# A change to a kernel

A Trainium2 kernel in raw Bass. Each change is traced through the code before it is run; then its result is given, and at the end why.

## The inputs

The reference program's inputs, by name, type and shape:

~~~text
x: float32 [3125, 128]
src: int32 [100000]
dst: int32 [100000]
edge_type_8: int32 [100000]
edge_weight1: float32 [100000, 1]
L0_gnn_W1l: float32 [128, 128]
L0_gnn_b1: float32 [128]
L0_gnn_W1r: float32 [128, 128]
L0_gnn_W2l: float32 [128, 128]
L0_gnn_b2: float32 [128]
L0_gnn_W2r: float32 [128, 128]
L1_gnn_q_w0: float32 [128, 128]
L1_gnn_q_b0: float32 [128]
L1_gnn_k_w0: float32 [128, 128]
L1_gnn_k_b0: float32 [128]
L1_gnn_v_w0: float32 [128, 128]
L1_gnn_v_b0: float32 [128]
L1_gnn_s_w0: float32 [128, 128]
L1_gnn_s_b0: float32 [128]
L1_gnn_q_w1: float32 [128, 128]
L1_gnn_q_b1: float32 [128]
L1_gnn_k_w1: float32 [128, 128]
L1_gnn_k_b1: float32 [128]
L1_gnn_v_w1: float32 [128, 128]
L1_gnn_v_b1: float32 [128]
L1_gnn_s_w1: float32 [128, 128]
L1_gnn_s_b1: float32 [128]
L2_gnn_Wq: float32 [128, 128]
L2_gnn_bq: float32 [128]
L2_gnn_Wk: float32 [128, 128]
L2_gnn_bk: float32 [128]
L2_gnn_Wv: float32 [128, 128]
L2_gnn_bv: float32 [128]
L2_gnn_Wo: float32 [128, 128]
L2_gnn_bo: float32 [128]
L2_gnn_edge_bias: float32 [8, 8]
L2_gnn_W1: float32 [128, 128]
L2_gnn_b1: float32 [128]
L2_gnn_W2: float32 [128, 128]
L2_gnn_b2: float32 [128]
L2_gnn_g1: float32 [128]
L2_gnn_be1: float32 [128]
L2_gnn_g2: float32 [128]
L2_gnn_be2: float32 [128]
L3_gnn_W1: float32 [128, 128]
L3_gnn_b1: float32 [128]
L3_gnn_W2: float32 [128, 128]
L3_gnn_b2: float32 [128]
~~~

## The kernel

This version passes the check below. Parts that the changes do not touch are left out, as marked.

~~~python
from contextlib import ExitStack
import concourse.bass as bass
from concourse import mybir
F32 = mybir.dt.float32
BF16 = mybir.dt.bfloat16
F8 = mybir.dt.float8e4
I32 = mybir.dt.int32
U8 = mybir.dt.uint8
ALU = mybir.AluOpType
ACT = mybir.ActivationFunctionType
AX = mybir.AxisListType
P = 128
N = 3125
E = 100000
D = 128
HEADS = 8
CH = D // HEADS
TYPES = 8
NB = 25
WIN = 2
NX = N // NB
NP = P
NODES = NP * NB
EVEN = 112
GROUP = 14
GROUPS = 56
RING = 3
OUT = 2
LOOPS = GROUPS // RING
# ... lines 30 to 35 left out
MAKE = 3
# ... lines 37 to 42 stand in the diff
STEPS = GROUP * GROUPS
# ... lines 44 to 48 left out
AW = D + 2 * HEADS
# ... lines 50 to 80 left out
BLOCKS = [(b, min(b + PER_BANK, NB)) for b in range(0, NB, PER_BANK)]
NBLK = len(BLOCKS)
PIECE = NB // PIECES
QBUF = 3
LINEAR = 6
# ... lines 86 to 89 left out
SUM, ATT, MAX = "sum", "att", "max"
KINDS = [SUM, SUM, ATT, ATT, ATT, MAX, MAX]
PASSES = len(KINDS)
# ... lines 93 to 104 left out
def in_stages(phase, after=0):
# ... lines 106 to 110 left out
def out_last(phase, after=0):
# ... lines 112 to 116 left out
def ordered(phase, order, after=0):
# ... lines 118 to 136 left out
def gnn_kernel(nc, A):
    JOB, TAKEN, BY_VECTOR = job_plan()
    MARK = {}
    NORM = {}
    def job_end(name, b):
        first, n = JOB[name, b]
        return TAKEN[first + n - 1]
    ctx = ExitStack()
    with ctx:
        def sb(name, shape, dt=F32):
            return ctx.enter_context(nc.sbuf_tensor(name, shape, dt))
        def sem(name):
            return ctx.enter_context(nc.semaphore(name))
        def dram(name, shape, dt=F32):
            return nc.dram_tensor(name, shape, dt, kind="Internal").ap()
        table = {k: dram(f"table{k}", [NODES, 2 * D if KINDS[k] == ATT else D]) for k in range(PASSES)
# ... lines 153 to 158 left out
        bias_rows = dram("bias_rows", [BIASES * D])
        sources = dram("sources", [PICKED, P])
# ... lines 161 to 166 stand in the diff
        window = arena[:, WINDOW_AT:WINDOW_AT + 2 * QROWS * D].rearrange("p (s r f) -> p s r f", s=2, r=QROWS)
        ring_plain = arena[:, 0:RING * GROUP * D].rearrange("p (s j w) -> p s j w", s=RING, j=GROUP)
# ... lines 169 to 171 left out
        out_att = outs[:, :].rearrange("p (s j w) -> p s j w", s=OUT, j=GROUP)
        work = sb("work", [P, 8192])
        XR = sb("XR", [P, NB, D])
        H = sb("H", [P, NB, D])
        KEEP = sb("KEEP", [P, NB * D])
        src_i = sb("src_i", [P, STEPS], I32)
        dst_i = sb("dst_i", [P, STEPS], I32)
        flags = sb("flags", [P, GROUPS, GROUP + 1])
        bias = sb("bias", [P, STEPS, HEADS])
# ... lines 181 to 199 left out
        parts3 = arena[:, TABLE_AT:TABLE_AT + 3 * NB * D // 2].bitcast(BF16).rearrange(
            "p (a i f) -> p a i f", a=3, f=D)
# ... lines 202 to 207 stand in the diff
        unsorted_i = sb("unsorted_i", [P, 1], I32)
        slow_i = sb("slow_i", [P, 1], I32)
# ... lines 210 to 213 left out
        before = sb("before", [P, 1], I32)
# ... lines 215 to 219 left out
        tails = sb("tails", [P, 3, D])
        contT = sb("contT", [P, P])
        contF = sb("contF", [P, P])
        head = sb("head", [P, AW])
# ... lines 224 to 242 left out
        LD = sb("LD", [P, 2, HEADS, GROUP + 1])
# ... lines 244 to 264 left out
        bias_flat = bias[:, :, :].rearrange("p t h -> p (t h)")
# ... lines 266 to 269 left out
        LOW_AT = NB * P + STEPS
# ... lines 271 to 279 stand in the diff
        type_i = work[:, 6 * STEPS:7 * STEPS].bitcast(I32)
        hot_ty = work[:, NB * P + STEPS:NB * P + STEPS + GROUP * TYPES].rearrange("p (j k) -> p j k", k=TYPES)
        bias_k = work[:, NB * P + STEPS + GROUP * TYPES:MORE_AT].rearrange(
            "p (j h k) -> p j h k", k=TYPES, h=HEADS)
        REST_AT = 2 * NB * D + PER_BANK * D
# ... lines 285 to 290 stand in the diff
        hots_made = [flat[:, 0:MAKE * HOT].bitcast(BF16).rearrange("p (u i e) -> p u i e", u=MAKE, e=P)
                     for flat in (bias_flat, work)]
# ... lines 293 to 342 left out
        node_part = ua_flat[:, 256:256 + NB]
# ... lines 344 to 349 stand in the diff
            return count_sets[b % 2 if k == 0 else b % 3].bitcast(BF16).rearrange("p (t c) -> p t c", t=NB)
        def by_edge(a):
            return a.rearrange("p (f t) -> p t f", t=GROUP + 1)[:, 1:GROUP + 1, :]
        def column(a, t):
            return a.rearrange("p (f t) -> p f t", t=GROUP + 1)[:, :, t]
        banks_ps = ctx.enter_context(nc.psum_tensor("banks_ps", [P, 4 * 512], F32))
        bank = [banks_ps[:, b * 512:(b + 1) * 512] for b in range(4)]
# ... lines 357 to 361 left out
        msg = banks_ps[:, 0:GS]
# ... lines 363 to 366 left out
        def product_ps(k, b):
# ... lines 368 to 374 stand in the diff
        s_weights = sem("weights_loaded")
        s_parts = sem("bias_parts_laid")
        s_const = sem("constants_made")
        s_zero = sem("constants_cleared")
        s_before = sem("before_loaded")
        s_flagT = sem("flags_transposed")
        s_vec = sem("vec_done")
# ... lines 382 to 403 left out
        s_on = sem("carried_on")
# ... lines 405 to 407 left out
        s_att = sem("att_steps")
        s_weigh = sem("weights_exped")
        s_rows = sem("att_rows_laid")
        s_hot = sem("hots_made")
        s_hist = sem("hist_groups")
        s_bias = sem("bias_steps")
# ... lines 414 to 416 left out
        s_kvq = [sem(f"kvq_stored{i}") for i in range(QBUF)]
# ... lines 418 to 451 left out
# ... lines 452 to 461 stand in the diff
# ... lines 462 to 477 left out
        def source_loads(k, g):
            return 16 * ((GROUPS - PICK_FROM) // 2 * sum(bool(made(j)) for j in range(k)) + (g - PICK_FROM) // 2 + 1)
        land_count = {}
# ... lines 481 to 487 stand in the diff
        def window_landed(k, span):
            return 16 * (att_number(k) * (SPANS // 2) + span // 2 + 1)
        def window_moved(k, g):
            return att_number(k) * (MOVES * SPANS) + g // SHARE * MOVES + g % SHARE
        def stored(k, g):
            return 16 * ((k - 2) * (GROUPS // OUT + g % OUT) + g // OUT)
# ... lines 494 to 501 left out
        rows_base = {k: per_att(k, lambda j: 2) + scanned(k, -1) + k - 2 for k in range(PASSES)}
        far_base = {k: per_att(k, lambda j: 2) for k in range(PASSES)}
        def after_a(k, g, i):
            first = A_STEPS[k] * g + B_STEPS * (g - 1)
            if isinstance(g, int) and g == 0:
                first = 0
            if isinstance(g, int) and g == GROUPS - 1 and i > 1:
                first += B_STEPS
            return first + att_base[k] + i
# ... lines 511 to 528 left out
        colb = sb("colb", [P, 1])
# ... lines 530 to 537 stand in the diff
            return 2
        def kvq_count(k, b):
            mine = range(b % QBUF, NBLK, QBUF)
            return 16 * (att_number(k) * sum(kvq_stores(i) for i in mine) + sum(kvq_stores(i) for i in mine if i <= b))
# ... lines 542 to 547 left out
        def _(v):
            done = [0]
            def step(ins, mark=None):
                done[0] += 1
                ins.then_inc(s_vec, 1)
                v.wait_ge(s_vec, done[0])
                if mark:
                    MARK[mark] = done[0]
# ... lines 556 to 582 left out
            def mapped(name, src, dst, b, row, more, mark=None):
                for i in range(*BLOCKS[b]):
                    ins = v.scalar_tensor_tensor(src[0:NP, i, :], src[0:NP, i, :], mean_var[0:NP, i, 0:1],
# ... lines 586 to 588 left out
                for i in range(*BLOCKS[b]):
                    ins = v.scalar_tensor_tensor(dst[0:NP, i, :], src[0:NP, i, :], rinv[0:NP, i:i + 1], more(i),
# ... lines 591 to 644 left out
            for stage, b in in_stages("start"):
                if stage == 0:
                    if b == 0:
                        v.wait_ge(s_spare, 16)
                    v.wait_ge(s_x[b], 32)
# ... lines 650 to 656 stand in the diff
            step(v.tensor_scalar(cell_after, cell_after_i, float(WIN * CODE), None, ALU.mult))
# ... lines 658 to 681 left out
            step(v.tensor_copy(tile_base[:, :], first_i[:, :]))
# ... lines 683 to 688 stand in the diff
            step(v.tensor_tensor(equal[:, 1:STEPS], dstf[:, 1:STEPS], dstf[:, 0:STEPS - 1], ALU.is_equal))
# ... lines 690 to 747 left out
            def cell_hots(n):
# ... lines 749 to 753 left out
                for hot, tab, no, width in ((lo_hot, lo_tab, lo_no, P), (key_hot, key_tab, key_no, KEYS)):
                    wide = [P, RUNS, width, RUN]
                    ins = v.tensor_tensor(hot[n % 2], tab[:, mine].rearrange("p (h c) -> p h c", c=RUN).unsqueeze(2)
# ... lines 757 to 831 left out
            def one_hots(k, g):
                v.wait_ge(s_tile, made_group(k, g) + 1)
                for u in made(k):
                    for piece in range(PIECES):
                        t0, t1 = piece * PIECE, (piece + 1) * PIECE
                        ins = v.tensor_tensor(hot_made[u, g % 2][:, t0:t1, :],
# ... lines 838 to 840 left out
            def take_block_apart(k, b):
# ... lines 842 to 849 left out
                rest = work[:, REST_AT:REST_AT + (b1 - b0) * D].rearrange("p (i f) -> p i f", f=D)
# ... lines 851 to 887 left out
            def part_a(k, g):
                s, b, first = g % RING, g % 2, g * GROUP
                n = 0
                def chain(ins):
                    nonlocal n
                    n += 1
                    ins.then_inc(s_att, 1)
                    v.wait_ge(s_att, after_a(k, g, n))
                wide = [P, GROUP, D]
                v.wait_ge(s_laid, g + (att_number(k) * GROUPS + 1))
                chain(v.copy_predicated(prod, late[:, first:first + GROUP].unsqueeze(2).to_broadcast(wide),
                                        next_q.unsqueeze(1).to_broadcast(wide)))
                if g + 1 < GROUPS:
# ... lines 901 to 912 stand in the diff
                                      fences[:, b, :, 1:GROUP + 1], ALU.add))
                chain(v.tensor_tensor(DE[:, b, :, :, :], UA[:, b, :, :, 1:GROUP + 1],
# ... lines 915 to 920 stand in the diff
# ... lines 921 to 927 left out
            def part_b(k, g):
                s, b = g % RING, g % 2
                n = 0
                def chain(ins):
                    nonlocal n
                    n += 1
                    ins.then_inc(s_att, 1)
# ... lines 935 to 950 stand in the diff
                turned = cin_ps[:, 0:3 * P].rearrange("p (a q) -> p a q", a=3)
                if KINDS[k] == MAX:
                    step(v.tensor_tensor_scan(carT[:, 0, :], fenceT[:, :], turned[:, 0, :], NEG, ALU.add, ALU.max))
                else:
# ... lines 955 to 960 left out
                    v.wait_ge(s_cexp, att_number(k) + 1)
# ... lines 962 to 970 left out
            def join_heads(k):
# ... lines 972 to 987 left out
                vals = head[:, 0:D].rearrange("p (h c) -> p h c", c=CH)
# ... lines 989 to 996 left out
            def finish_setup():
# ... lines 998 to 1005 left out
# ... lines 1006 to 1012 stand in the diff
# ... lines 1013 to 1018 left out
                rest = brow[:, 0:LINEAR, :]
                for i, part in enumerate(parts):
                    step(v.tensor_copy(part, rest), "biases")
                    if i < 2:
                        step(v.tensor_tensor(brow_rest, rest, part, ALU.subtract))
                        rest = brow_rest
            def run_pass(k):
# ... lines 1026 to 1030 left out
                else:
                    part_a(k, 0)
                    for g in range(GROUPS):
                        if g + 1 < GROUPS:
# ... lines 1035 to 1042 stand in the diff
                             f"tails{k}")
# ... lines 1044 to 1093 left out
            def attended(k, b, mark=None):
# ... lines 1095 to 1103 left out
                vals = rows3[:, :, 0:D].rearrange("p i (h c) -> p i h c", c=CH)
                step(v.tensor_tensor(vals, vals, r3.unsqueeze(3).to_broadcast([NP, b1 - b0, HEADS, CH]), ALU.mult),
                     mark)
            def projected(k, name, b, n_w):
                b0, b1 = BLOCKS[b]
                used = kvq_count(k, b) - 16 * kvq_stores(b)
                if b == 0:
                    v.wait_ge(s_brow, 16 * (att_number(k) + 1))
                if used:
                    v.wait_ge(s_kvq[b % QBUF], used)
                for i in range(b0, b1):
# ... lines 1115 to 1119 left out
                    v.tensor_tensor(kvq[:, b % QBUF, i - b0, :], ps[:, 0:3 * D], bias_row[0:NP, 0:3 * D],
                                    ALU.add).then_inc(s_evict, 1)
# ... lines 1122 to 1129 stand in the diff
                v.wait_ge(s_pe, j + 1)
                ps = bank[j % 4][0:NP, 0:(b1 - b0) * D].rearrange("p (i f) -> p i f", f=D)
# ... lines 1132 to 1224 left out
        def _(act):
# ... lines 1226 to 1300 left out
            def stage_far(k, s, first):
                act.copy(near_idx[:, s, 0, :], src_i[:, bass.ds(first, GROUP)]).then_inc(s_idx, 1)
                act.activation(near_idx[:, s, 1, :], dst_i[:, bass.ds(first, GROUP)], ACT.Copy)\
                    .then_inc(s_idx, 1)
            def weigh(k, b, g):
                act.wait_ge(s_att, after_a(k, g, A_STEPS[k]))
                act.activation(LD[:, b, :, 1:GROUP + 1], DE[:, b, 0, :, :], ACT.Exp).then_inc(s_weigh, 1)
                act.activation(dB[b].rearrange("p (h c t) -> p h c t", h=HEADS, c=CH)[:, :, :, 1:GROUP + 1],
                               DE[:, b, 0, :, :].unsqueeze(2).to_broadcast([P, HEADS, CH, GROUP]), ACT.Exp)\
                    .then_inc(s_weigh, 1)
# ... lines 1311 to 1317 stand in the diff
                    carry_on(s, 1 - b)
                act.wait_ge(s_store[b], store_done)
# ... lines 1320 to 1326 stand in the diff
            def last_max(s, b):
                act.copy(UA[:, b, 1, :, 0], MS[:, (s - 1) % RING, :, GROUP])
            def lay_queries(k, s, b, g):
# ... lines 1330 to 1338 left out
                act.copy(prod, rows3[:, 0, :].unsqueeze(1).to_broadcast([P, GROUP, D])).then_inc(s_laid, 1)
# ... lines 1340 to 1351 left out
            def near_pass(k):
# ... lines 1353 to 1355 left out
                for g in range(GROUPS):
                    if g + 2 < GROUPS:
                        weigh(k, (g + 1) % 2, g + 1)
                        lay_queries(k, (g + 2) % RING, g % 2, g + 2)
# ... lines 1360 to 1365 stand in the diff
                lay_far(k, 0, 0, 0)
                begin_carry(k)
                lay_far(k, 1, 1, 1)
                def far_group(s, b, g, store_done):
# ... lines 1370 to 1379 stand in the diff
                    if g + 1 == GROUPS:
                        weigh_last(k)
                    if g + 2 < GROUPS:
                        weigh(k, (g + 1) % 2, g + 1)
# ... lines 1384 to 1389 stand in the diff
# ... lines 1390 to 1394 left out
                act.wait_ge(s_act, job_end({5: "up4", 6: "lin5"}[k], NBLK - 1))
                if k == 5:
                    act.wait_ge(s_evict, job_end("down4", NBLK - 1))
# ... lines 1398 to 1424 left out
            def number_tiles(k, g):
# ... lines 1426 to 1428 left out
                act.activation(pick_tile[:, g % 2, :, :], source_rows[:, g % 2, :, :], ACT.Relu,
                               bias=tile_base[:, 0:1]).then_inc(s_tile, 1)
# ... lines 1431 to 1510 left out
        def _(pe):
# ... lines 1512 to 1553 left out
            def await_count(semaphore, value, each, it):
                if it is None:
                    pe.wait_ge(semaphore, value)
                else:
                    pe.wait_ge(semaphore, it * each + value)
                    pe.nop(nofuse=True)
            def pick(k, g, it=None):
                await_count(s_onehot, made_group(k, g) + 1, 2, it)
                for t in range(NB):
                    if t == TURN_AT and g > PICK_FROM:
                        turn_picked(k, g - 1, it)
                    for a in range(3):
# ... lines 1566 to 1571 stand in the diff
                for u in range(MAKE):
# ... lines 1573 to 1745 left out
            for stage, b in in_stages("sage2"):
                if stage == 3:
                    pe.wait_ge(s_norm, NORM["in2", b])
# ... lines 1749 to 1754 stand in the diff
                    pe.wait_ge(s_vec, MARK[f"in3_{b}"])
# ... lines 1756 to 1761 stand in the diff
                    pe.wait_ge(s_norm, NORM["in4", b])
# ... lines 1763 to 1768 stand in the diff
                    pe.wait_ge(s_vec, MARK[f"att4_{b}"])
# ... lines 1770 to 1800 left out
        def _(sp):
            def by_part(a):
                return a.rearrange("(p i) f -> p i f", i=NB)
# ... lines 1804 to 1828 left out
            for i, n in enumerate(B_ORDER):
                sp.dma_start(brow[:, i, :], A[n].unsqueeze(0)).then_inc(s_weights, 16)
# ... lines 1831 to 1835 left out
            sp.dma_start(colb[:, :], A["L2_gnn_b1"].unsqueeze(1), allow_slow_non_contiguous=True)\
                .then_inc(s_weights, 16)
# ... lines 1838 to 1843 stand in the diff
                        load_sources(k, PICK_FROM + i)
                for g in range(GROUPS):
                    for half, (j0, j1) in enumerate(HALVES if g == GROUPS - 1 else [(0, GROUP)]):
                        if KINDS[k] == ATT:
                            sp.wait_ge(s_rows, rows_base[k] + 2 * (g + 1) + half)
                        else:
                            sp.wait_ge(s_rows, rows_base[k] + g + 1 + half)
                        sp.dma_start(dst[:, (g * GROUP + j0) * w:(g * GROUP + j1) * w],
                                     slot_out(k, g)[:, j0:j1, :].rearrange("p j f -> p (j f)"))\
# ... lines 1853 to 1858 stand in the diff
                    sp.wait_ge(s_tile, n - 1)
# ... lines 1860 to 1883 left out
            def store_kvq(k, name):
                for b, (b0, b1) in enumerate(BLOCKS):
# ... lines 1886 to 1889 left out
                    sp.dma_start(block_of(table[k], b), rows3[:, :, 0:2 * D]).then_inc(done, 16)
                    sp.dma_start(block_of(qtable[k], b), queries).then_inc(done, 16)
            def store_linear(k, name):
                for b, (b0, b1) in enumerate(BLOCKS):
                    sp.wait_ge(s_act, job_end(name, b))
# ... lines 1895 to 1902 stand in the diff
# ... lines 1903 to 1919 left out
            for b in range(NCB):
# ... lines 1921 to 1926 stand in the diff
# ... lines 1927 to 1933 left out
            for b, (b0, b1) in enumerate(BLOCKS):
                sp.wait_ge(s_norm, NORM["h5", b])
                sp.dma_start(block_of(table[5], b), H[0:NP, b0:b1, :]).then_inc(s_table, 16)
# ... lines 1937 to 1943 left out
            sp.wait_ge(s_out, 32 * NBLK)
        @block.gpsimd
        def _(pool):
            pool.iota(lo_iota_i[:, :], [[1, LO]], base=0, channel_multiplier=0).then_inc(s_const, 1)
            pool.iota(first_i[:, :], [[0, 1]], base=1, channel_multiplier=-NB).then_inc(s_const, 1)
            pool.iota(part_i[:, :], [[0, 1]], base=-1, channel_multiplier=STEPS).then_inc(s_const, 1)
            pool.iota(column_no_i, [[1, STEPS]], base=0, channel_multiplier=0).then_inc(s_const, 1)
# ... lines 1951 to 1957 stand in the diff
                               pattern=[[1, HI]], channel_multiplier=-1).then_inc(s_const, 1)
            pool.iota(lo_no_i, [[1, P], [0, RUN]], base=0, channel_multiplier=0).then_inc(s_const, 1)
            pool.iota(key_no_i, [[1, NB], [P // 4, WIN], [0, RUN]], base=0, channel_multiplier=0).then_inc(s_const, 1)
            pool.iota(cell_no_i, [[1, CELLS]], base=0, channel_multiplier=0).then_inc(s_const, 1)
# ... lines 1962 to 1967 stand in the diff
# ... lines 1968 to 1970 left out
# ... lines 1971 to 1977 stand in the diff
                    pool.nop(nofuse=True)
                for j in range(GROUP):
                    fetch(far_q[k][:, j, :], qtable[k], near_idx[:, s, 1, j:j + 1], s_query)
            def run_pass(k):
                if KINDS[k] == ATT:
                    for b in range(NBLK - QBUF, NBLK):
                        pool.wait_ge(s_kvq[b % QBUF], kvq_count(k, b))
                else:
                    pool.wait_ge(s_table, table_count(k))
                if KINDS[k] != ATT:
                    for g in range(GROUPS):
                        if g >= RING:
                            pool.wait_ge(s_spread, scanned(k, g - RING))
                        for j in range(GROUP - picks(k, g)):
                            fetch(ring_plain[:, g % RING, j, :], table[k], src_i[:, g * GROUP + j:g * GROUP + j + 1],
# ... lines 1993 to 2001 stand in the diff
                        far_group(k, g % RING, g)
                with pool.Else():
                    fetch_window(k, 0)
                    for g in range(GROUPS):
                        s, first = g % RING, g * GROUP
                        if g >= RING:
# ... lines 2008 to 2014 stand in the diff
                pool.wait_ge(s_norm, 3 * NBLK + b + 1)
                rows3 = H[:, b0:b1, :]
                rest = work[:, REST_AT:REST_AT + (b1 - b0) * D].rearrange("p (i f) -> p i f", f=D)
# ... lines 2018 to 2021 left out
                pool.tensor_tensor(rest, rows3, parts3[:, 0, b0:b1, :], ALU.subtract).then_inc(s_apart, 1)
                pool.wait_ge(s_apart, 5 * b + 2)
                pool.tensor_copy(parts3[:, 1, b0:b1, :], rest).then_inc(s_apart, 1)
                pool.wait_ge(s_apart, 5 * b + 3)
                pool.tensor_tensor(rest, rest, parts3[:, 1, b0:b1, :], ALU.subtract).then_inc(s_apart, 1)
# ... lines 2027 to 2069 left out
            pool.wait_ge(s_const, 7)
# ... lines 2071 to 2076 left out
            for g in range(COPIES):
# ... lines 2078 to 2083 stand in the diff
            slow = pool.value_load(slow_i[0:1, 0:1], min_val=0, max_val=1)
# ... lines 2085 to 2108 left out
~~~

## The check

Each version is built for the chip and then run in the instruction-level simulator with its race detector on. The run must end, and the outputs must be finite and agree with the reference within bounds. A version can fail by a data race, a semaphore race, a deadlock, NaN or inf, wrong values, a read of memory that it has not written, or a refusal by the build. The simulator fills memory that was never written with NaN and refuses most reads of bytes that still belong to an earlier tile.

## Change 1, to the kernel above

~~~diff
--- before.py
+++ after.py
@@ -37,6 +37,14 @@
 PICKED = (GROUPS - PICK_FROM) * MAKE
 TURN_AT = 12
 SHARE = 7
+ROW_FROM = 12
+ROW_PICKS = GROUPS - ROW_FROM
+UNIT = 2
+UNITS = -(-25 // UNIT)
+UNIT_BUF = 3
+UNITS_AT = (5, 2, 1, 1, 1, 1, 1, 1)
+HOT_ROWS = 1 << 12
+CLEAR_EACH = 5
 QROWS = SHARE + 1
 SPANS = GROUPS // SHARE
 MOVES = SHARE - 1
@@ -161,6 +169,8 @@
         codes = dram("codes", [SLICES, SLICE], I32)
         kept_counts = dram("kept_counts", [NCB, P, NB * SLOTS], BF16)
         slot_sums = dram("slot_sums", [NCB * SLOTS, D])
+        row_hots = dram("row_hots", [ROW_PICKS * HOT_ROWS * P, 1], U8)
+        kept_bias = dram("kept_bias", [P, STEPS * HEADS])
         WINDOW_AT = RING * GROUP * 2 * D
         arena = sb("arena", [P, WINDOW_AT + 2 * QROWS * D])
         ring = arena[:, 0:RING * GROUP * 2 * D].rearrange("p (s j w) -> p s j w", s=RING, j=GROUP)
@@ -202,6 +212,7 @@
         h_flat = H[:, :, :].rearrange("p i f -> p (i f)")
         tile_no = KEEP[:, 0:NB * P // 2].bitcast(BF16).rearrange("p (i e) -> p i e", e=P)
         tile_base = sb("tile_base", [P, 1])
+        one_8 = sb("one_8", [P, 4], U8)
         first_i = sb("first_i", [P, 1], I32)
         late = sb("late", [P, STEPS], U8)
         next_on = sb("next_on", [P, GROUPS], U8)
@@ -271,9 +282,19 @@
         brow_low = work[0:1, LOW_AT:LOW_AT + LINEAR * D].bitcast(BF16).rearrange("p (a i f) -> p a i f", a=2, f=D)
         brow_rest = work[0:1, LOW_AT + LINEAR * D:LOW_AT + 2 * LINEAR * D].rearrange("p (i f) -> p i f", f=D)
         GD, GS = GROUP * D, (GROUP + 1) * D
-        far_q = {k: (KEEP[:, 0:GD] if k == 4 else H[:, 0:GROUP, :].rearrange("p j f -> p (j f)"))
-                 .rearrange("p (j f) -> p j f", j=GROUP) for k in range(PASSES) if KINDS[k] == ATT}
+        far_q = {k: arena[:, WINDOW_AT:WINDOW_AT + GD].rearrange("p (j f) -> p j f", j=GROUP)
+                 for k in range(PASSES) if KINDS[k] == ATT}
         dB = [work[:, b * GS:(b + 1) * GS] for b in range(2)]
+        OS = work[:, 2 * GS:3 * GS]
+        ODD_AT = 3 * GS
+        ROW_AT = ODD_AT + D
+        HOT_WORDS = NB * P // 4
+        BIAS_AT = ROW_AT + 2 * HOT_WORDS
+        BIAS_BUF = 4
+        row_hot = [work[:, ROW_AT + b * HOT_WORDS:ROW_AT + (b + 1) * HOT_WORDS].bitcast(U8) for b in range(2)]
+        units = work[:, ROW_AT:ROW_AT + UNIT_BUF * UNIT * 2 * D].rearrange("p (b i f) -> p b i f", b=UNIT_BUF, f=2 * D)
+        bias_in = work[:, BIAS_AT:BIAS_AT + BIAS_BUF * GROUP * HEADS].rearrange(
+            "p (b j h) -> p b j h", b=BIAS_BUF, h=HEADS)
         lohi = work[:, 0:STEPS].bitcast(BF16).rearrange("p (a t) -> p a t", a=2)
         lohi_i = work[:, 2 * STEPS:4 * STEPS].bitcast(I32).rearrange("p (a t) -> p a t", a=2)
         typef = work[:, NB * P:NB * P + STEPS]
@@ -285,6 +306,16 @@
         columns = work[:, LOW_AT + 17 * D + NB * P // 2:LOW_AT + 17 * D + NB * P // 2 + PICKED]
         columns_at = LOW_AT + 17 * D + NB * P // 2 + PICKED
         columns_turned = work[0:PICKED // 2, columns_at:columns_at + 2 * P].rearrange("p (a e) -> p a e", a=2)
+        rows_in = {k: (KEEP[:, :] if k == 4 else H[:, :, :].rearrange("p i f -> p (i f)")).bitcast(BF16)
+                   .rearrange("p (i f) -> p i f", f=2 * D) for k in range(PASSES) if KINDS[k] == ATT}
+        more_rows = bias_flat[:, 0:(2 * NB - 1) * D].bitcast(BF16).rearrange("p (i f) -> p i f", f=2 * D)
+        odd_row = work[:, ODD_AT:ODD_AT + D].bitcast(BF16).rearrange("p (i f) -> p i f", f=2 * D)
+        def row_parts(k, a, t0, t1):
+            if a == 0:
+                return rows_in[k][:, t0:t1, :]
+            if a == 2 and t1 == NB:
+                return odd_row[:, t0 - (NB - 1):1, :]
+            return more_rows[:, (a - 1) * NB + t0:(a - 1) * NB + t1, :]
         HOT = NB * P // 2
         hot_made = {(u, b): (bias_flat, work)[b][:, u * HOT:(u + 1) * HOT].bitcast(BF16).rearrange(
             "p (i e) -> p i e", e=P) for u in range(MAKE) for b in range(2)}
@@ -344,6 +375,9 @@
         node_part_i = ua_flat[:, 288:288 + NB].bitcast(I32)
         node_half = ua_flat[:, 320:320 + NB]
         sum_i = rden[:, :, :].rearrange("p i h -> p (i h)")[:, 0:NB].bitcast(I32)
+        hot_at = head[:, 0:ROW_PICKS].bitcast(I32)
+        hot_base = tails[:, 2, 0:ROW_PICKS].bitcast(I32)
+        hot_edge = tails[:, 2, ROW_PICKS:2 * ROW_PICKS].bitcast(I32)
         ident_bf = carE[:, 0, 0:P // 2].bitcast(BF16)
         ones_sq = carE[:, 1, 0:P // 2].bitcast(BF16)
         def count_set(k, b):
@@ -368,7 +402,9 @@
             return cin_ps if k == 0 or b % 2 == 0 else hist_ps
         picked_ps = [ps[:, 0:MAKE * P].rearrange("p (u e) -> p u e", u=MAKE) for ps in (cin_ps, cout_ps)]
         upright_ps = [ps[:, 0:MAKE * D].rearrange("p (j f) -> p j f", j=MAKE) for ps in (hist_ps, flag_ps)]
-        LA = banks_ps[:, GS:GS + HEADS * (GROUP + 1)].rearrange("p (h t) -> p h t", h=HEADS)
+        LA_AT = 3 * 512
+        LA = banks_ps[:, LA_AT:LA_AT + HEADS * (GROUP + 1)].rearrange("p (h t) -> p h t", h=HEADS)
+        row_ps = [bank[b][:, 0:2 * D] for b in range(2)]
         s_x = [sem(f"x_loaded{b}") for b in range(NBLK)]
         s_spare = sem("spare_rows_filled")
         s_edges = sem("edges_loaded")
@@ -452,10 +488,29 @@
         s_patch = sem("heads_stored")
         s_node = [sem(f"node_rows_landed{b}") for b in range(NBLK)]
         s_out = sem("output_stored")
+        s_zeroed = sem("row_onehots_cleared")
+        s_ones = sem("row_onehots_set")
+        s_hots = [sem(f"row_onehots_loaded{b}") for b in range(2)]
+        s_unit = [sem(f"table_units_loaded{b}") for b in range(UNIT_BUF)]
+        s_split = sem("table_units_split")
+        s_row_pick = sem("table_rows_picked")
+        s_row_laid = sem("table_rows_laid")
+        s_bias_kept = sem("edge_bias_kept")
+        s_bias_in = [sem(f"edge_bias_loaded{b}") for b in range(BIAS_BUF)]
+        def att_number(k):
+            return [j for j in range(PASSES) if KINDS[j] == ATT].index(k)
         def uses(s, g=GROUPS):
             return len(range(s, g, RING))
         def picks(k, g):
             return PICKS[k] if k in PICKS and g >= PICK_FROM else 0
+        def row_picks(k, g):
+            return int(KINDS[k] == ATT and g >= ROW_FROM)
+        def row_pick(k, g):
+            return att_number(k) * ROW_PICKS + g - ROW_FROM
+        def hots_loaded(k, g):
+            return 16 * (att_number(k) * (ROW_PICKS // 2) + (g - ROW_FROM) // 2 + 1)
+        def units_loaded(k, i):
+            return 16 * (att_number(k) * len(range(i % UNIT_BUF, UNITS, UNIT_BUF)) + i // UNIT_BUF + 1)
         def made(k):
             return list(range(picks(k, GROUPS - 1)))
         def at(k, b):
@@ -481,7 +536,7 @@
         so_far = [0] * RING
         for pass_k in range(2, PASSES):
             for group in range(GROUPS):
-                so_far[group % RING] += 16 * (GROUP - picks(pass_k, group))
+                so_far[group % RING] += 16 * (GROUP - picks(pass_k, group) - row_picks(pass_k, group))
                 land_count[pass_k, group] = so_far[group % RING]
         def landed(k, g):
             return land_count[k, g]
@@ -530,8 +585,6 @@
         N_WEIGHTS = len(W_ORDER) + len(B_ORDER) + len(AFFINE) + 2
         def cin_count(k):
             return k - 1
-        def att_number(k):
-            return [j for j in range(PASSES) if KINDS[j] == ATT].index(k)
         def table_count(k):
             return 16 * NBLK * sum(KINDS[j] == MAX for j in range(k + 1))
         def kvq_stores(b):
@@ -650,7 +703,7 @@
                     moments("h0", XR, b)
                 elif stage == 1:
                     inverse_root("h0", b, True)
-            v.wait_ge(s_const, 13)
+            v.wait_ge(s_const, 15)
             step(v.tensor_copy(lo_no, lo_no_i.rearrange("p (n c) -> p n c", c=RUN)))
             step(v.tensor_copy(key_no, key_no_i.rearrange("p (n c) -> p n c", c=RUN)))
             step(v.tensor_copy(slice_no, slice_no_i))
@@ -683,6 +736,11 @@
             step(v.tensor_copy(columns.rearrange("p (g u) -> p g u", u=MAKE),
                                src_i[:, :].rearrange("p (g j) -> p g j", j=GROUP)[:, PICK_FROM:GROUPS, GROUP - MAKE:GROUP]),
                  "columns")
+            step(v.tensor_single_scalar(hot_base, hot_base, (HOT_ROWS * P).bit_length() - 1, ALU.logical_shift_left))
+            step(v.tensor_tensor(hot_base, hot_base, hot_edge, ALU.bitwise_or))
+            step(v.tensor_copy(hot_at, src_i[:, :].rearrange("p (g j) -> p g j", j=GROUP)[:, ROW_FROM:GROUPS, GROUP - 1]))
+            step(v.tensor_single_scalar(hot_at, hot_at, P.bit_length() - 1, ALU.logical_shift_left))
+            step(v.tensor_tensor(hot_at, hot_at, hot_base, ALU.bitwise_or), "hot_at")
             step(v.memset(window, 0.0))
             step(v.memset(zero_bf[:, :], 0.0))
             step(v.memset(equal[:, 0:1], 0.0))
@@ -901,12 +959,16 @@
                     move_on(k, g + 1)
                 else:
                     part_b(k, g - 1)
+                split_units(k, g)
                 v.wait_ge(s_land[s], landed(k, g))
+                if row_picks(k, g):
+                    v.wait_ge(s_row_laid, row_pick(k, g) + 1)
                 chain(v.tensor_tensor(prod, prod, ring[:, s, :, 0:D], ALU.mult))
                 scores = UA[:, b, 1, :, 1:GROUP + 1].rearrange("p h j -> p j h")
                 chain(v.tensor_reduce(scores, prod.rearrange("p j (h c) -> p j h c", c=CH), AX.X, ALU.add))
                 if k == 4:
-                    chain(v.tensor_tensor(scores, scores, bias[:, first:first + GROUP, :], ALU.add))
+                    v.wait_ge(s_bias_in[g % BIAS_BUF], 16 * (g // BIAS_BUF + 1))
+                    chain(v.tensor_tensor(scores, scores, bias_in[:, g % BIAS_BUF, :, :], ALU.add))
                 chain(v.tensor_tensor_scan(flat(MS[:, s, :, :]), flat(fences[:, b, :, :]), flat(UA[:, b, 1, :, :]), 0.0,
                                            ALU.add, ALU.max))
                 chain(v.tensor_tensor(UA[:, b, 0, :, 1:GROUP + 1], MS[:, s, :, 0:GROUP],
@@ -915,6 +977,22 @@
                                       MS[:, s, :, 1:GROUP + 1].unsqueeze(1).to_broadcast([P, 2, HEADS, GROUP]),
                                       ALU.subtract))
                 assert n == A_STEPS[k]
+            def split_units(k, g):
+                if g >= len(UNITS_AT):
+                    return
+                if k == 2 and g == 0:
+                    v.wait_ge(s_bias_kept, 16)
+                for i in range(sum(UNITS_AT[:g]), sum(UNITS_AT[:g + 1])):
+                    t0, t1 = i * UNIT, min((i + 1) * UNIT, NB)
+                    rest = units[:, i % UNIT_BUF, 0:t1 - t0, :]
+                    v.wait_ge(s_unit[i % UNIT_BUF], units_loaded(k, i))
+                    for a in range(3):
+                        part = row_parts(k, a, t0, t1)
+                        ins = v.tensor_copy(part, rest)
+                        if a < 2:
+                            step(ins)
+                            step(v.tensor_tensor(rest, rest, part, ALU.subtract))
+                    ins.then_inc(s_split, 1)
             def move_on(k, g):
                 if g % SHARE == 0:
                     return
@@ -935,16 +1013,16 @@
                     v.wait_ge(s_att, after_b(k, g, n))
                 v.wait_ge(s_weigh, g * 3 + (weigh_base[k] + 3))
                 v.wait_ge(s_on, g + (att_number(k) * GROUPS + 1))
-                if g:
-                    v.wait_ge(s_rows, rows_base[k] + 2 * g)
                 chain(v.tensor_tensor_scan(flat(LS[:, s, :, :]), flat(LD[:, b, :, :]), flat(LA), 0.0,
                                            ALU.mult, ALU.add))
                 vals = ring[:, s, :, D:2 * D].rearrange("p j (h c) -> p j h c", c=CH)
                 wts = LA[:, :, 1:GROUP + 1].rearrange("p h j -> p j h").unsqueeze(3).to_broadcast(
                     [P, GROUP, HEADS, CH])
-                chain(v.tensor_tensor(by_edge(msg).rearrange("p j (h c) -> p j h c", c=CH), vals, wts,
+                if g:
+                    v.wait_ge(s_rows, rows_base[k] + 2 * g)
+                chain(v.tensor_tensor(by_edge(OS).rearrange("p j (h c) -> p j h c", c=CH), vals, wts,
                                       ALU.mult))
-                chain(v.tensor_tensor_scan(msg, dB[b], msg, 0.0, ALU.mult, ALU.add))
+                chain(v.tensor_tensor_scan(OS, dB[b], OS, 0.0, ALU.mult, ALU.add))
                 assert n == B_STEPS
             def carry_scan(k):
                 v.wait_ge(s_cin, cin_count(k))
@@ -1006,7 +1084,6 @@
                 step(v.tensor_copy(contT[:, :], flag_ps[:, P:2 * P]))
                 step(v.tensor_scalar(contF[:, :], contT[:, :], -1.0, -NEG, ALU.add, ALU.mult))
                 step(v.tensor_scalar(fenceT[:, :], whole[:, :], -1.0, -NEG, ALU.add, ALU.mult))
-                step(v.memset(LD[:, :, :, :], 0.0))
                 step(v.memset(ones_bf[:, :], 1.0))
             def prepare_weights():
                 v.wait_ge(s_weights, 16 * N_WEIGHTS)
@@ -1035,8 +1112,7 @@
                             part_a(k, g + 1)
                         if g + 2 != GROUPS:
                             part_b(k, g)
-                    v.wait_ge(s_rows, rows_base[k] + 2 * GROUPS + 1)
-                    step(v.tensor_copy(tails[:, 0, :], column(msg, GROUP)))
+                    step(v.tensor_copy(tails[:, 0, :], column(OS, GROUP)))
                     for i, a in ((1, MS), (2, LS)):
                         step(v.tensor_copy(tails[:, i, :].rearrange("p (h c) -> p h c", c=CH),
                                            a[:, (GROUPS - 1) % RING, :, GROUP].unsqueeze(2).to_broadcast([P, HEADS, CH])),
@@ -1122,8 +1198,8 @@
                 v.wait_ge(s_evict, job_end(name, b))
             def clear_carries(k, name):
                 v.wait_ge(s_evict, job_end(name, NBLK - 1))
-                step(v.memset(banks_ps[:, :], 0.0))
-                step(v.memset(work[:, 0:2 * GS], 0.0), f"cleared{k}")
+                step(v.memset(LA, 0.0))
+                step(v.memset(work[:, 0:3 * GS], 0.0), f"cleared{k}")
             def with_residual(name, dst, residual, b):
                 b0, b1 = BLOCKS[b]
                 j = JOB[name, b][0]
@@ -1311,7 +1387,7 @@
             def carry_on(s, to):
                 act.activation(LA[:, :, 1:GROUP + 1], DE[:, to, 1, :, :], ACT.Exp).then_inc(s_weigh, 1)
                 act.copy(LA[:, :, 0], LS[:, s, :, GROUP])
-                act.copy(column(msg, 0), column(msg, GROUP)).then_inc(s_on, 1)
+                act.copy(column(OS, 0), column(OS, GROUP)).then_inc(s_on, 1)
             def lay_rows(k, s, b, g, store_done):
                 act.wait_ge(s_att, after_b(k, g, B_STEPS))
                 if not (isinstance(g, int) and g >= GROUPS - 2):
@@ -1320,7 +1396,10 @@
                 act.copy(out_att[:, b, :, D:AW].rearrange("p j (a h) -> p j a h", a=2),
                          MLS[:, s, :, :, 1:GROUP + 1].rearrange("p a h j -> p j a h")).then_inc(s_rows, 1)
                 for j0, j1 in HALVES if isinstance(g, int) and g == GROUPS - 1 else [(0, GROUP)]:
-                    act.copy(out_att[:, b, j0:j1, 0:D], by_edge(msg)[:, j0:j1, :]).then_inc(s_rows, 1)
+                    act.copy(out_att[:, b, j0:j1, 0:D], by_edge(OS)[:, j0:j1, :]).then_inc(s_rows, 1)
+            def lay_pick(k, s, b, n):
+                act.wait_ge(s_row_pick, n + 1)
+                act.copy(ring[:, s, GROUP - 1, :], row_ps[b]).then_inc(s_row_laid, 1)
             def lay_fences(b, g):
                 act.copy(fences[:, b, :, :],
                          flags[:, bass.ds(g, 1), :].to_broadcast([P, HEADS, GROUP + 1]))
@@ -1360,6 +1439,8 @@
                     if g + 1 == GROUPS:
                         weigh_last(k)
                     lay_rows(k, g % RING, g % 2, g, stored(k, g))
+                    if ROW_FROM <= g + RING < GROUPS:
+                        lay_pick(k, g % RING, (g + RING) % 2, row_pick(k, g + RING))
             def far_pass(k):
                 for s in range(RING):
                     stage_far(k, s, s * GROUP)
@@ -1370,10 +1451,14 @@
                     weigh(k, 1 - b, g + 1)
                     lay_far(k, (s + 2) % RING, b, g + 2)
                     lay_rows(k, s, b, g, store_done)
+                    if not isinstance(g, int) or ROW_FROM <= g + RING:
+                        lay_pick(k, s, 1 - b, g + (row_pick(k, 0) + RING))
                     stage_far(k, s, (g + RING) * GROUP)
                 SIX = RING * OUT
                 whole_sixes = (GROUPS - RING) // SIX
-                with act.Fori(0, whole_sixes) as it:
+                for g in range(ROW_FROM):
+                    far_group(g % RING, g % OUT, g, stored(k, g))
+                with act.Fori(ROW_FROM // SIX, whole_sixes) as it:
                     for i in range(SIX):
                         far_group(i % RING, i % OUT, it * SIX + i, it * (16 * SIX // OUT) + stored(k, i))
                 for g in range(whole_sixes * SIX, GROUPS):
@@ -1384,6 +1469,7 @@
                         lay_far(k, (g + 2) % RING, g % 2, g + 2)
                     lay_rows(k, g % RING, g % 2, g, stored(k, g))
                     if g + RING < GROUPS:
+                        lay_pick(k, g % RING, (g + RING) % 2, row_pick(k, g + RING))
                         stage_far(k, g % RING, (g + RING) * GROUP)
             def run_pass(k):
                 if KINDS[k] == ATT:
@@ -1566,6 +1652,28 @@
                         ins = pe.matmul(picked_ps[g % 2], parts3[:, a, t, :], hots_made[g % 2][:, :, t, :],
                                         start=t == a == 0, stop=t == NB - 1 and a == 2)
                 ins.then_inc(s_pick, 1)
+            def pick_table_row(k, g, it=None):
+                n = row_pick(k, g)
+                if it is None:
+                    pe.wait_ge(s_hots[g % 2], hots_loaded(k, g))
+                    if n >= 2:
+                        pe.wait_ge(s_row_laid, n - 1)
+                else:
+                    await_count(s_hots[g % 2], hots_loaded(k, g), 16, it)
+                    await_count(s_row_laid, n - 1, 2, it)
+                hot = row_hot[g % 2].bitcast(F8).rearrange("p (i e) -> p i e", e=P)
+                for t in range(NB):
+                    for a in range(3):
+                        ins = pe.matmul(row_ps[g % 2], hot[:, t, :], row_parts(k, a, t, t + 1)[:, 0, :],
+                                        start=t == a == 0, stop=t == NB - 1 and a == 2)
+                ins.then_inc(s_row_pick, 1)
+            def pick_table_rows(k):
+                pe.wait_ge(s_split, UNITS * (att_number(k) + 1))
+                for g in range(ROW_FROM, ROW_FROM + 2):
+                    pick_table_row(k, g)
+                with pe.Fori(0, ROW_PICKS // 2 - 1) as it:
+                    for g in range(ROW_FROM + 2, ROW_FROM + 4):
+                        pick_table_row(k, g, it)
             def turn_picked(k, g, it=None):
                 await_count(s_whole, made_group(k, g) + 1, 2, it)
                 await_count(s_spread, scanned(k, g - 2), 2, it)
@@ -1749,6 +1857,7 @@
                     turn("T_in2", b, H)
                 elif stage == 4:
                     project("qkvs2", b, wi["L1_gnn_k_w0"], 4, "T_in2")
+            pick_table_rows(2)
             carry_turns(2)
             for stage, b in in_stages("conv1"):
                 if stage == 0:
@@ -1756,6 +1865,7 @@
                     turn("T_in3", b, node_rows(2))
                 else:
                     project("qkvs3", b, wi["L1_gnn_k_w1"], 4, "T_in3")
+            pick_table_rows(3)
             carry_turns(3)
             for stage, b in in_stages("conv2"):
                 if stage == 2:
@@ -1763,6 +1873,7 @@
                     turn("T_in4", b, H)
                 elif stage == 3:
                     project("qkv4", b, wi["L2_gnn_Wk"], 3, "T_in4")
+            pick_table_rows(4)
             carry_turns(4)
             for stage, b in in_stages("graph"):
                 if stage == 0:
@@ -1838,6 +1949,14 @@
             def store_rows(k):
                 w = AW if KINDS[k] == ATT else D
                 dst = rows[KINDS[k]].rearrange("(p t) f -> p (t f)", t=STEPS)
+                if KINDS[k] == ATT:
+                    for b in range(NBLK - QBUF, NBLK):
+                        sp.wait_ge(s_kvq[b % QBUF], kvq_count(k, b))
+                    if k == 4:
+                        for g in range(BIAS_BUF):
+                            load_bias(g)
+                    for i in range(sum(UNITS_AT[:3])):
+                        load_unit(k, i)
                 if k in PICKS:
                     sp.wait_ge(s_sources, 16)
                     for i in range(3):
@@ -1853,6 +1972,41 @@
                             .then_inc(s_store[g % OUT], 16)
                     if k in PICKS and g + 5 < GROUPS:
                         load_sources(k, g + 5)
+                    if KINDS[k] == ATT:
+                        if sum(UNITS_AT[:3]) + g < UNITS:
+                            load_unit(k, sum(UNITS_AT[:3]) + g)
+                        if k == 4 and g + BIAS_BUF < GROUPS:
+                            load_bias(g + BIAS_BUF)
+                        if g == ROW_FROM - 4:
+                            load_hots(k, ROW_FROM)
+                            load_hots(k, ROW_FROM + 1)
+                        if ROW_FROM + 2 <= g + 5 < GROUPS:
+                            load_hots(k, g + 5)
+            def load_unit(k, i):
+                if i >= UNIT_BUF:
+                    sp.wait_ge(s_split, att_number(k) * UNITS + i - UNIT_BUF + 1)
+                t0, t1 = i * UNIT, min((i + 1) * UNIT, NB)
+                sp.dma_start(units[0:NP, i % UNIT_BUF, 0:t1 - t0, :], by_part(table[k])[:, t0:t1, :])\
+                    .then_inc(s_unit[i % UNIT_BUF], 16)
+            def load_bias(g):
+                if g >= BIAS_BUF:
+                    sp.wait_ge(s_att, after_a(4, g - BIAS_BUF, 3))
+                sp.dma_start(bias_in[:, g % BIAS_BUF, :, :].rearrange("p j h -> p (j h)"),
+                             kept_bias[:, g * GROUP * HEADS:(g + 1) * GROUP * HEADS]).then_inc(s_bias_in[g % BIAS_BUF], 16)
+            def load_hots(k, g):
+                if g == ROW_FROM:
+                    sp.wait_ge(s_split, UNITS * (att_number(k) + 1))
+                    sp.wait_ge(s_ones, 16 * ROW_PICKS)
+                if g - 2 >= ROW_FROM:
+                    sp.wait_ge(s_row_pick, row_pick(k, g - 2) + 1)
+                first = (g - ROW_FROM) * HOT_ROWS * P
+                sp.dma_start(row_hot[g % 2], row_hots[first:first + NB * P * P, 0].rearrange("(p e) -> p e", p=P))\
+                    .then_inc(s_hots[g % 2], 16)
+            def clear_hots(h):
+                first = h * HOT_ROWS * P
+                zeros = LD[:, :, :, :].rearrange("p b h t -> p (b h t)")[:, 0:NB * P // 20].bitcast(U8)
+                sp.dma_start(row_hots[first:first + NB * P * P, 0].rearrange("(p r e) -> p r e", p=P, r=5),
+                             zeros.unsqueeze(1).to_broadcast([P, 5, NB * P // 5])).then_inc(s_zeroed, 16)
             def load_sources(k, g):
                 first, n = (g - PICK_FROM) * MAKE, made_group(k, g)
                 if n >= 2:
@@ -1895,8 +2049,11 @@
                     sp.dma_start(block_of(table[k], b), H[0:NP, b0:b1, :]).then_inc(s_table, 16)
             sp.wait_ge(s_turned_sb, 1)
             sp.dma_start(sources.rearrange("(a r) e -> r a e", a=2), columns_turned).then_inc(s_sources, 16)
+            sp.wait_ge(s_zero, 4)
             for b in range(NCB):
                 store_counts(b)
+                for h in range(CLEAR_EACH * b, min(CLEAR_EACH * (b + 1), ROW_PICKS)):
+                    clear_hots(h)
                 if b >= 2:
                     store_slots(0, b - 2)
                 if b == HIST_FROM + 2:
@@ -1921,6 +2078,8 @@
                 store_slots(1, b)
                 if b + 3 < NCB:
                     load_counts(b + 3)
+            sp.wait_ge(s_bias, GROUPS * 3)
+            sp.dma_start(kept_bias, bias_flat).then_inc(s_bias_kept, 16)
             sp.wait_ge(s_brows, 16)
             spread_biases(2)
             store_kvq(2, "qkvs2")
@@ -1951,7 +2110,9 @@
             pool.iota(part_less_i, [[1, P]], base=0, channel_multiplier=-1).then_inc(s_const, 1)
             pool.memset(ident[:, :], 0.0).then_inc(s_zero, 1)
             pool.memset(upper[:, :], 1.0).then_inc(s_zero, 1)
-            pool.wait_ge(s_zero, 2)
+            pool.memset(LD[:, :, :, :], 0.0).then_inc(s_zero, 1)
+            pool.memset(one_8[:, :], 56).then_inc(s_zero, 1)
+            pool.wait_ge(s_zero, 4)
             pool.affine_select(out=ident[:, :], in_=ident[:, :], compare_op=ALU.not_equal, fill=1.0, base=0,
                                pattern=[[-1, P]], channel_multiplier=1).then_inc(s_const, 1)
             pool.affine_select(out=upper[:, :], in_=upper[:, :], compare_op=ALU.is_gt, fill=0.0, base=0,
@@ -1962,6 +2123,8 @@
             pool.iota(slice_no_i, [[1, FIRSTS]], base=0, channel_multiplier=FIRSTS).then_inc(s_const, 1)
             pool.iota(cell_after_i, [[P, COPIES]], base=1, channel_multiplier=1).then_inc(s_const, 1)
             pool.iota(node_no_i, [[1, NB]], base=0, channel_multiplier=NB).then_inc(s_const, 1)
+            pool.iota(hot_base, [[1, ROW_PICKS]], base=0, channel_multiplier=0).then_inc(s_const, 1)
+            pool.iota(hot_edge, [[0, ROW_PICKS]], base=0, channel_multiplier=1).then_inc(s_const, 1)
             def fetch(dst, tab, idx, done):
                 pool.indirect_dma_start(dst, None, tab, bass.IndirectOffsetOnAxis(ap=idx, axis=0))\
                     .then_inc(done, 16)
@@ -1971,7 +2134,7 @@
             def far_group(k, s, g):
                 pool.wait_ge(s_idx, g * 2 + (far_base[k] + 2))
                 pool.nop(nofuse=True)
-                for j in range(GROUP):
+                for j in range(GROUP - (not isinstance(g, int) or row_picks(k, g))):
                     fetch(ring[:, s, j, :], table[k], near_idx[:, s, 0, j:j + 1], s_land[s])
                 if not (isinstance(g, int) and g == 0):
                     pool.wait_ge(s_laid, g + att_number(k) * GROUPS)
@@ -1993,9 +2156,9 @@
                                   s_land[g % RING])
                     return
                 with pool.If(slow > 0):
-                    for g in range(RING):
-                        far_group(k, g, g)
-                    with pool.Fori(1, LOOPS) as it:
+                    for g in range(ROW_FROM):
+                        far_group(k, g % RING, g)
+                    with pool.Fori(ROW_FROM // RING, LOOPS) as it:
                         for s in range(RING):
                             far_group(k, s, it * RING + s)
                     for g in range(LOOPS * RING, GROUPS):
@@ -2008,7 +2171,7 @@
                             pool.wait_ge(s_att, after_b(k, g - RING, 2))
                         if g % SHARE == SHARE - 2 and g + 2 < GROUPS:
                             fetch_window(k, (g + 2) // SHARE)
-                        for j in range(GROUP):
+                        for j in range(GROUP - row_picks(k, g)):
                             fetch(ring[:, s, j, :], table[k], src_i[:, first + j:first + j + 1], s_land[s])
             def take_block_apart(b):
                 b0, b1 = BLOCKS[b]
@@ -2078,6 +2241,11 @@
                 if g == TURN:
                     pool.wait_ge(s_vec, MARK["cells_b"])
                 fetch(raw[:, g, :], codes, cell_slice[:, g:g + 1], s_raw[g // TURN])
+            pool.wait_ge(s_vec, MARK["hot_at"])
+            for h in range(ROW_PICKS):
+                pool.wait_ge(s_zeroed, 16 * (h + 1))
+                pool.indirect_dma_start(row_hots, bass.IndirectOffsetOnAxis(ap=hot_at[:, h:h + 1], axis=0),
+                                        one_8[:, 0:1], None).then_inc(s_ones, 16)
             fetch_nodes(0)
             fetch_nodes(1)
             pool.wait_ge(s_vec, MARK["windows"])
~~~

### Trace

1. Hunks in order.
 - Constants: ROW_FROM 12, ROW_PICKS 44, UNITS 13, UNIT_BUF 3, CLEAR_EACH 5.
 - DRAM tensors `row_hots` and `kept_bias`; `one_8` in SBUF.
 - `far_q` moves to the window area of `arena`. `work` gains OS, odd_row, row_hot/units and bias_in. `more_rows` overlays `bias_flat`.
 - `hot_at` goes in `head`, `hot_base` and `hot_edge` in `tails`.
 - LA moves to bank 3; `row_ps` takes banks 0 and 1.
 - Semaphores s_zeroed, s_ones, s_hots, s_unit, s_split, s_row_pick, s_row_laid, s_bias_kept, s_bias_in.
 - Vector: s_const 15, hot index arithmetic, split_units, OS in place of msg, LD memset removed.
 - Scalar: lay_pick, and a far loop starting at group 12.
 - Tensor: pick_table_row. Sync: load_unit, load_bias, load_hots, clear_hots.
 - GpSimd: LD memset, iotas, one gather fewer per group, and 44 scatters.

2. Space in `work`. GS = 15·128 = 1920, so OS is 3840..5760, odd_row 5760..5888, ROW_AT 5888. Two hot tiles of 800 words end at 7488. The units need 3·2·256 = 1536 words and end at 7424. bias_in takes 4·112 = 448 and ends at 7936, below 8192. `more_rows` needs 49·128 = 6272 words, and bias has 784·8 = 6272. far_q needs 1792 of the 2048 window words. The overlays fit.

3. Hot layout. The index is `src << 7 | edge | h << 19`. The largest source slot, 3199, gives below 409600, inside one 524288 stride. load_hots reads partition p from byte 3200p, so byte t·128+e there is source 25p+t. `by_part(table[k])` places node 25p+t at partition p, column t. They match. The byte 56 is 0x38, which is 1.0 in fp8e4.

4. Units pipeline. UNITS_AT sums to 13. Sync loads 0 to 7 before any row store; load 7 waits for split count 5, which vector reaches in part_a(k,0). Group 1 takes units 5 and 6, group 2 unit 7, group 3 unit 8. Unit 8 is loaded after group 0 is stored, and part_b(0) comes before part_a(2). Unit 12 is used at group 7. Each slot has its own semaphore and its reload waits on s_split. Closed.

5. Does load_bias overwrite a slot too soon? It waits `after_a(4, g - BIAS_BUF, 3)`, while the printed part_a has copy_predicated as step 1, mult 2, reduce 3 and the bias add as 4. Step 3 alone would not cover the add. However, `load_bias(g + BIAS_BUF)` is issued after sync waited for group g's s_rows, which scalar increments after `after_b(k, g, B_STEPS)`. For g = 0 that is past part_a(4,0) altogether. The s_rows wait closes it.

6. Picked rows. For group 12, scalar does lay_pick in iteration 9, after lay_rows waited part_b(9), the last reader of ring slot 0. Vector waits `s_row_laid` n+1 before the multiply. The hots for 12 and 13 load at sync iteration 8, after s_split reaches 13 per pass. Group 14 loads at iteration 9 after pick 12. A middle trip, group 30: loaded at iteration 25 after pick 28, laid in iteration 27. The last, 55: loaded at 50, laid at 52. PE waits `n - 1` laid rows before reusing a bank. No cycle appears, and the gathers skip column 13 exactly when row_picks is 1.

7. PSUM. row_ps uses banks 0 and 1, LA bank 3, while OS is in SBUF. Scalar reads banks 0 and 1 only after s_row_pick. PE starts only after all 13 splits, which follow clear_carries' wait on evictions. Dropping the s_rows wait before the tails leaves two SBUF reads of OS, which do not conflict. In part_b the moved s_rows wait still precedes the first OS write.

8. LD. GpSimd clears it before `s_zero` reaches 4, and sync waits 4 before using it as a zero source. clear_hots uses 160 words of the 240. Scalar's first Exp into LD follows gathers that GpSimd issues after its s_zeroed waits. The last of those waits, for 16·44, counts all 44 clears and so gives that order.

9. The clears. Per b, sync issues `for h in range(CLEAR_EACH * b, min(CLEAR_EACH * (b + 1), ROW_PICKS)): clear_hots(h)`; each ends `.then_inc(s_zeroed, 16)` with no wait between. For b = 0, DMAs h = 0..4 are in flight together on one semaphore. The destinations are disjoint, so the clears themselves do not collide.

10. The waiter: `pool.wait_ge(s_zeroed, 16 * (h + 1))`, then a scatter into `row_hots` rows of region h. For h = 0 it waits for 16 while up to 80 may arrive from five DMAs. Does a value of 16 mean clear 0 landed? The Trainium skill on DMA says a DMA's up to 16 engines finish independently, each posting +1, and that with two DMAs in flight on one semaphore a wait for the first's count can pass on the second's early completions; it asks for one semaphore per in-flight slot. Thus clear 0 with 12 increments and clear 1 with 4 meet the wait, while part of region 0 is still to be zeroed. A late zero may then overwrite the scattered one.

11. Could another line order them? The wait for MARK["hot_at"] concerns vector index arithmetic only. Same sync queue gives no help, since the skill states completion is not FIFO per issuing engine. A wait for 16·44 would cover everything, but only h = 43 has it, after 43 earlier scatters. load_hots' `s_ones` at 704 covers the scatters as a total and does not repair the earlier waits. Of the other new stream semaphores, s_unit, s_hots and s_bias_in are split by slot; s_zeroed and `s_ones` are not.

12. Remaining: `s_const` gains two iotas, 13 to 15. bias is saved after s_bias reaches GROUPS·3, and vector waits s_bias_kept before overwriting it in pass 2. The skill says nothing on fp8 with bf16 operands in one matmul.

13. Forecast: the intermediate waits on s_zeroed can be met by increments of several unordered clear DMAs, on the first batch. This comes before any use of the rows, and is a semaphore race; the resulting clear-against-scatter overlap is the same fault seen as a data race, ranked second.

Verdict before the run: it fails with a semaphore race (chance of passing: 25 in 100).

### Result

The version failed with a semaphore race.

~~~text
SemaphoreRace: Pool (I-28054) waits for semaphore $210 row_onehots_cleared >= 16, which can be met by SP (I-26357) (incremented it to 16) and also by SP (I-26361) (incremented it to 80): on hardware the wait may pass after either.
~~~

## Trying a fix

Steps 9 and 10 found this fault. Pool's `row_onehots_cleared >= 16` is the wait for h = 0; the SP increments to 16 and 80 belong to the first and fifth unordered clears of batch 0. Only the full total identifies finished clears.

~~~diff
--- before.py
+++ after.py
@@ -2243,6 +2243,6 @@
                 fetch(raw[:, g, :], codes, cell_slice[:, g:g + 1], s_raw[g // TURN])
             pool.wait_ge(s_vec, MARK["hot_at"])
+            pool.wait_ge(s_zeroed, 16 * ROW_PICKS)
             for h in range(ROW_PICKS):
-                pool.wait_ge(s_zeroed, 16 * (h + 1))
                 pool.indirect_dma_start(row_hots, bass.IndirectOffsetOnAxis(ap=hot_at[:, h:h + 1], axis=0),
                                         one_8[:, 0:1], None).then_inc(s_ones, 16)
~~~

The single wait counts all 44 clears, 704, so no uncounted increment remains, and every scatter follows every clear. No cycle is added: `fetch_nodes(0)` already stood behind the 704 wait of h = 43, and Sync waits `s_ones` only in `load_hots`. The slot semaphores are reloaded behind their consumers. The remaining risk is a second fault in the picks, the reuse of H and KEEP, or the fp8 products, which the early stop hid. Chance of passing: 72 in 100.

The patched version passed the check.

The pass confirms that the one wait for 704 closes the reported race and that no second fault stops the check; the patched version was not run on a chip. The patch cures the fault: every clear has landed before the first scatter. It gives up the overlap of early scatters with later clears. No printed line shows the same slip. The other hunks passed together, and none was tested alone.

## Why change 1 failed

By the Trainium skill's page on DMA, a wait below the total that DMAs in flight on one semaphore can add does not say which of them has landed. Both the clears and the scatters are new with the change, and among the printed lines only the waits on `s_zeroed` put a scatter after its clear. A chip could go wrong too by the skill's account (not run): a late zero could land over the scattered byte, and the one-hot would pick a zero row.

The trace in hindsight. Steps 9 and 10 decided it, with step 11 ruling out other ordering. Two phrases of step 1 are wrong. It says "one gather fewer per group", but groups 0 to 11 keep 14 gathers and only those from 12 on drop one, as step 6 has it. It also says "LA moves to bank 3", but the old LA began at column GS = 1920, already inside bank 3 (1536 to 2047), so it moves only to the start of that bank. The verdict used neither phrase. The fault that step 13 ranked second, a late clear over a scatter, is closed in the patched version by the same wait. Its pass also settles for the build and the simulator the point step 12 left open, fp8 with bf16 operands, and agrees with steps 5 and 6 on the bias slots and the picked-row order. Step 11 noted that the body of `store_counts` is left out; the verdict did not rest on it.

To carry over. When several DMAs are issued without waits onto one semaphore, check every wait for less than the total of all increments then possible: such a wait does not say which DMA has landed, whereas a wait for the full total does.
